# A change to a kernel

A Trainium2 kernel in raw Bass. Each change is traced through the code before it is run; then its result is given, and at the end why.

## The inputs

From the reference program:

~~~python
kernel_name = 'mk_cond_seq_d1_seqx_r4_557c2a'
_drawn_inputs = setup_inputs
def setup_inputs(seed: int=0):
    np.random.seed(seed)
    _w = jnp.asarray
    def _rec_inputs():
        import jax
        import jax.numpy as jnp
        _rk = jax.random.key(seed)
        x = -1.528e-05 + 0.9999 * jax.random.normal(jax.random.fold_in(_rk, 1), (64, 64, 512), jnp.float32)
        _lenS = 64 - jax.random.randint(jax.random.fold_in(_rk, 7), (64,), 0, max(1, 64 // 4) + 1, jnp.int32)
        _lenS2 = 64 - jax.random.randint(jax.random.fold_in(_rk, 8), (64,), 0, max(1, 64 // 4) + 1, jnp.int32)
        itok_B_1_2 = jax.random.randint(jax.random.fold_in(_rk, 11), (64,), 1, 3, jnp.int32)
        return (x, itok_B_1_2)
    x, itok_B_1_2 = _rec_inputs()
    def _L0_cond_setup():
        import jax, jax.numpy as jnp
        import numpy as np
        B, S, H = (8, 512, 512)
        BN = 256
        E = 3
        LN_EPS = 1e-05
        key = jax.random.key(seed)
        ks = jax.random.split(key, 8)
        stream = jax.random.randint(ks[0], (B,), 0, E, dtype=jnp.int32)
        hidden_states = jax.random.normal(ks[1], (B, S, H), dtype=jnp.float32)
        W_down = jax.random.normal(ks[2], (E, H, BN), dtype=jnp.float32) * 0.02
        b_down = jnp.zeros((E, BN), dtype=jnp.float32)
        W_up = jax.random.normal(ks[3], (E, BN, H), dtype=jnp.float32) * 0.02
        b_up = jnp.zeros((E, H), dtype=jnp.float32)
        ln_w = jnp.ones((E, H), dtype=jnp.float32)
        ln_b = jnp.zeros((E, H), dtype=jnp.float32)
        return {'stream': stream, 'hidden_states': hidden_states, 'W_down': W_down, 'b_down': b_down, 'W_up': W_up, 'b_up': b_up, 'ln_w': ln_w, 'ln_b': ln_b}
    _L0_cond_all = _L0_cond_setup()
    _L0_cond_in = {k: v for k, v in _L0_cond_all.items() if k in ('W_down', 'b_down', 'W_up', 'b_up', 'ln_w', 'ln_b')}
    del _L0_cond_all
    return {'x': x, 'itok_B_1_2': itok_B_1_2, 'L0_cond_W_down': _L0_cond_in['W_down'], 'L0_cond_b_down': _L0_cond_in['b_down'], 'L0_cond_W_up': _L0_cond_in['W_up'], 'L0_cond_b_up': _L0_cond_in['b_up'], 'L0_cond_ln_w': _L0_cond_in['ln_w'], 'L0_cond_ln_b': _L0_cond_in['ln_b']}
def setup_inputs(seed=0):
    import zlib
    import numpy as np
    out = dict(_drawn_inputs(seed))
    spreads = {'L0_cond_b_down': (0.0, 0.413),
     'L0_cond_b_up': (0.0, 0.1),
     'L0_cond_ln_w': (1.0, 0.2),
     'L0_cond_ln_b': (0.0, 0.1)}
    factors = {}
    for name, (base, spread) in spreads.items():
        noise = np.random.default_rng([zlib.crc32(name.encode()), seed]).standard_normal(out[name].shape)
        drawn = base * np.exp(spread * noise) if base else spread * noise
        out[name] = jnp.asarray(drawn.astype(out[name].dtype))
    for name, factor in factors.items():
        out[name] = (out[name] * factor).astype(out[name].dtype)
    return out
~~~

## The kernel

This version passes the check below. Lines that stand in the diff are not repeated here, as marked.

~~~python
from contextlib import ExitStack
import concourse.bass as bass
from concourse import mybir
F32 = mybir.dt.float32
F32R = mybir.dt.float32r
I32 = mybir.dt.int32
ALU = mybir.AluOpType
ACT = mybir.ActivationFunctionType
P = 128
LN_EPS = 1e-5
def adapter_program(nc, x, itok, w_down, b_down, w_up, b_up, ln_w, ln_b, out):
    B, S, H = x.shape
    E, _, BN = w_down.shape
    assert 2 * S == P and H % P == 0 and BN % P == 0 and B & (B - 1) == 0
# ... lines 15 to 20 stand in the diff
    assert RANGE * SLOTS < 2 ** 24
    TO_EVEN = 1.5 * 2 ** 24
    LAST = TILES - 2
    FAR = 8
    DEEP = 4
    PAR = 2
    UNROLL = FAR
    STORE_A_LAG = FAR + 8
# ... lines 29 to 35 stand in the diff
        def ps(name, shape, dt=F32):
            return ctx.enter_context(nc.psum_tensor(name, shape, dt))
        def sem(name):
# ... lines 39 to 47 stand in the diff
        batch_col = sb("batch_col", [B, 1])
        wd = sb("wd", [P, E, KH, BN])
        wd_hi = sb("wd_hi", [P, E * KH * BN], F32R)
        wd_lo = sb("wd_lo", [P, E * KH * BN], F32R)
        wu = sb("wu", [P, E, KB, H])
        wu_hi = sb("wu_hi", [P, E * KB * H], F32R)
        wu_lo = sb("wu_lo", [P, E * KB * H], F32R)
        bd_rows = sb("bd_rows", [P, E * BN])
        bu_rows = sb("bu_rows", [P, E * H])
        lnw_rows = sb("lnw_rows", [P, E * H])
# ... lines 58 to 65 stand in the diff
        count = sb("count", [B, E - 1])
        even_count = sb("even_count", [B, E - 1])
        behind = sb("behind", [B, E - 1])
        slots_before = sb("slots_before", [B, E - 1])
        ahead = sb("ahead", [B, 1])
        pos = sb("pos", [B, 1])
        code = sb("code", [B, 1])
        key_col = sb("key_col", [B, 1])
        onehot = sb("onehot", [B, SLOTS])
        zero_row = sb("zero_row", [1, SLOTS])
        key_filled = sb("key_filled", [1, 1 + SLOTS], I32)
        key_f = sb("key_f", [1, 1 + SLOTS])
        slot_batch = sb("slot_batch", [1, SLOTS], I32)
        slot_batch_f = sb("slot_batch_f", [1, SLOTS])
        slot_same = sb("slot_same", [1, SLOTS])
# ... lines 81 to 86 stand in the diff
        xT_lo = sb("xT_lo", [P, PAR, KH * P], F32R)
        hb = sb("hb", [P, PAR, BN])
        g = sb("g", [P, PAR, BN])
        gT_hi = sb("gT_hi", [P, PAR, KB * P], F32R)
        gT_lo = sb("gT_lo", [P, PAR, KB * P], F32R)
        r_stats = sb("r_stats", [P, DEEP, 6])
        r_mv = sb("r_mv", [P, DEEP, 2])
        var_eps = sb("var_eps", [P, DEEP])
        rstd = sb("rstd", [P, DEEP])
        scaled = sb("scaled", [P, DEEP, H])
        normed = sb("normed", [P, PAR, H])
        res = sb("res", [P, FAR, H])
        xT_ps = [ps(f"xT_ps{i}", [P, KH * P]) for i in range(PAR)]
        hg_ps = [ps(f"hg_ps{i}", [P, 2 * BN]) for i in range(PAR)]
        h_ps = [hg[:, 0:BN] for hg in hg_ps]
        gT_ps = [hg[:, BN:2 * BN] for hg in hg_ps]
        y_ps = [ps(f"y_ps{i}", [P, H]) for i in range(YBANKS)]
        key_ps = hg_ps[1]
        bd_banks = [y_ps[E][:], hg_ps[0][:, 0:E * BN - H]]
# ... lines 106 to 118 stand in the diff
        w_hi_ready = sem("w_hi_ready")
        wd_lo_ready = sem("wd_lo_ready")
        wu_lo_ready = sem("wu_lo_ready")
        x_in = [sem(f"x_in{i}") for i in range(FAR)]
        xT_ready = sem("xT_ready")
        xhi_ready = sem("xhi_ready")
        xlo_ready = sem("xlo_ready")
        h_ready = sem("h_ready")
        hb_ready = sem("hb_ready")
        g_ready = sem("g_ready")
        gT_ready = sem("gT_ready")
        ghi_ready = sem("ghi_ready")
        glo_ready = sem("glo_ready")
        y_ready = sem("y_ready")
        xb_ready = sem("xb_ready")
        spread = sem("spread")
        bd_ready = sem("bd_ready")
        bu_ready = sem("bu_ready")
        seeded = sem("seeded")
        stats_ready = sem("stats_ready")
        mv_ready = sem("mv_ready")
        var_ready = sem("var_ready")
        rstd_ready = sem("rstd_ready")
        scaled_ready = sem("scaled_ready")
        normed_ready = sem("normed_ready")
        res_ready = sem("res_ready")
        last_ready = sem("last_ready")
        stored = [sem(f"stored{i}") for i in range(FAR)]
        def ds(start, n):
            return bass.ds(start, n)
        def expert_of(eng, t):
            return nc.values_load(tile_expert[0:1, ds(t, 1)], engines=[eng.engine], min_val=0, max_val=E - 1,
                                  skip_runtime_bounds_check_because="the sort clamps the experts")
        def landed_count(t, c):
            return 32 * (t // FAR + 1) if isinstance(t, int) else t * (32 // FAR) + 32 - (32 // FAR) * (c % FAR)
        def tiles(eng, step, first, last):
            whole = (last + 1 - first) // UNROLL
            with eng.Fori(0, whole) as k:
                for c in range(UNROLL):
                    step(k * UNROLL + (first + c), (first + c) % UNROLL)
            for t in range(first + whole * UNROLL, last + 1):
                step(t, t % UNROLL)
        def from_tile(t, n):
            return not isinstance(t, int) or t >= n
        def exists(t):
            return not isinstance(t, int) or 0 <= t < TILES
        def rows_of(vector, rows):
# ... lines 166 to 174 stand in the diff
                                     wd_hi[:, part].bitcast(F32), ALU.subtract)
        def w_up_low(eng, e):
            part = slice(e * KB * H, (e + 1) * KB * H)
            return eng.tensor_tensor(wu_lo[:, part], wu[:, e, :, :].rearrange("p c n -> p (c n)"),
                                     wu_hi[:, part].bitcast(F32), ALU.subtract)
# ... lines 180 to 187 stand in the diff
            def entries(t, first, n):
                sp.reg_load(io_regs[:n], io_table[0:1, ds(3 * t + first, n)])
                return [sp.snap(reg, min_val=0, max_val=B - 1) for reg in io_regs[:n]]
            def load(t, c, batches):
                if from_tile(t, FAR):
                    sp.wait_ge(xT_ready, t - FAR + 1)
                    sp.wait_ge(xb_ready, t - FAR + 1)
                for half in range(2):
                    batch = x[ds(batches[half], 1), :, :].rearrange("a s h -> (a s) h")
                    sp.dma_start(x_sb[half * S:(half + 1) * S, c % FAR, :], batch).then_inc(x_in[c % FAR], 16)
            def store(t, c, batch):
                if isinstance(t, int) and t >= LAST:
                    sp.wait_ge(last_ready, t - LAST + 1)
                else:
# ... lines 202 to 214 stand in the diff
            for t in range(5, STORE_A_LAG):
                load(t, t, entries(t, 0, 2))
            sp.wait_ge(slots_ready, 3)
            def body(t, c):
                batch_a, batch_b, out_a = entries(t, 0, 3)
                load(t, c, (batch_a, batch_b))
                store(t - STORE_A_LAG, c - STORE_A_LAG, out_a)
            tiles(sp, body, STORE_A_LAG, TILES - 1)
            sp.reg_load(last_regs, slot_store[0:1, SLOTS - 2 * EARLY:SLOTS - 1])
            for t in range(TILES - STORE_A_LAG, TILES - EARLY):
                store(t, t, *entries(t + STORE_A_LAG, 2, 1))
            for i in range(EARLY):
                t = TILES - EARLY + i
                store(t, t, sp.snap(last_regs[2 * i], min_val=0, max_val=B - 1))
            for i in range(FAR):
                sp.wait_ge(stored[i], 32 * len(range(i, TILES, FAR)))
        @block.gpsimd
        def _(pool):
# ... lines 233 to 243 stand in the diff
            pool.affine_select(out=ident[:], in_=ident[:], compare_op=ALU.not_equal, fill=1.0, base=0,
                               pattern=[[-1, P]], channel_multiplier=1).then_inc(const_ready, 1)
            pool.wait_ge(slots_ready, 2)
            def add_bias(t, c):
                e = expert_of(pool, t)
                pool.wait_ge(x_in[c % FAR], landed_count(t, c))
                if from_tile(t, DEEP):
                    pool.wait_ge(seeded, t - DEEP + 1)
                pool.tensor_tensor(xb[:, c % DEEP, :], x_sb[:, c % FAR, :], bu_rows[:, ds(e * H, H)],
                                   ALU.add).then_inc(xb_ready, 1)
            def power(t, c):
                pool.wait_ge(var_ready, t + 1)
                pool.tensor_tensor(rstd[:, c % DEEP:c % DEEP + 1], var_eps[:, c % DEEP:c % DEEP + 1], half_neg[:],
                                   ALU.pow).then_inc(rstd_ready, 1)
            def shift(t, c):
                e = expert_of(pool, t)
                pool.wait_ge(normed_ready, t + 1)
                if from_tile(t, FAR):
                    pool.wait_ge(stored[c % FAR], landed_count(t - FAR, c))
                pool.tensor_tensor(res[:, c % FAR, :], normed[:, c % PAR, :], lnb_rows[:, ds(e * H, H)],
                                   ALU.add).then_inc(res_ready, 1)
            pool.wait_ge(bu_ready, E)
            for t in range(DEEP):
                add_bias(t, t)
            pool.wait_ge(lnb_in, 16)
            def body(t, c):
                if exists(t - 1):
                    shift(t - 1, c - 1)
                power(t, c)
                add_bias(t + DEEP, c + DEEP)
# ... lines 274 to 282 stand in the diff
        @block.scalar
        def _(act):
            act.dma_start(itok_all_i[:], rows_of(itok, B)).then_inc(itok_in, 16)
            for e in range(E):
                load_w_down(act, e)
            act.wait_ge(const_ready, 1)
            act.activation(gelu_junk[:], half_neg[:], ACT.Gelu)
            def place(t):
                return nc.values_load(slot_store[0:1, ds(2 * t + 1, 1)], engines=[act.engine], min_val=0,
                                      max_val=B - 1,
                                      skip_runtime_bounds_check_because="the DMA skips what is beyond B - 1")
            def store(t, c, batch=None):
                if batch is None:
                    batch = place(t)
                if isinstance(t, int) and t >= LAST:
                    act.wait_ge(last_ready, t - LAST + 1)
                else:
                    act.wait_ge(res_ready, t + 1)
                act.dma_start(out[ds(batch, 1), :, :].rearrange("a s h -> (a s) h"), res[S:P, c % FAR, :],
                              bounds_check="skip_entire_dma").then_inc(stored[c % FAR], 16)
            def x_hi(t, c):
                act.wait_ge(xT_ready, t + 1)
                act.copy(xT_hi[:, c % PAR, :], xT_ps[c % PAR][:]).then_inc(xhi_ready, 1)
            def gelu(t, c):
                act.wait_ge(hb_ready, t + 1)
                act.activation(g[:, c % PAR, :], hb[:, c % PAR, :], ACT.Gelu).then_inc(g_ready, 1)
            def g_hi(t, c):
                act.wait_ge(gT_ready, t + 1)
                act.copy(gT_hi[:, c % PAR, :], gT_ps[c % PAR]).then_inc(ghi_ready, 1)
            def seed(t, c):
                act.wait_ge(xb_ready, t + 1)
                if from_tile(t, YBANKS):
                    act.wait_ge(scaled_ready, t - YBANKS + 1)
                act.copy(y_ps[c % YBANKS][:], xb[:, c % DEEP, :]).then_inc(seeded, 1)
            def rescale(t, c):
                act.wait_ge(scaled_ready, t + 1)
                act.wait_ge(rstd_ready, t + 1)
                if from_tile(t, PAR):
                    act.wait_ge(res_ready, t - PAR + 1)
                act.activation(normed[:, c % PAR, :], scaled[:, c % DEEP, :], ACT.Copy,
                               scale=rstd[:, c % DEEP:c % DEEP + 1]).then_inc(normed_ready, 1)
            def wd_high(e):
                act.wait_ge(wd_in[e], 16)
                act.copy(wd_hi[:, e * KH * BN:(e + 1) * KH * BN],
                         wd[:, e, :, :].rearrange("p c n -> p (c n)")).then_inc(w_hi_ready, 1)
            def wu_high(e):
                act.wait_ge(wu_in[e], 16)
                act.copy(wu_hi[:, e * KB * H:(e + 1) * KB * H],
                         wu[:, e, :, :].rearrange("p c n -> p (c n)")).then_inc(w_hi_ready, 1)
            def keep_down_bias(part):
                act.wait_ge(spread, part + 1)
                n = bd_banks[part].shape[1]
                act.copy(bd_rows[:, part * H:part * H + n], bd_banks[part]).then_inc(bd_ready, 1)
# ... lines 336 to 357 stand in the diff
                    g_hi(t - 1, c - 1)
                if from_tile(t, STORE_B_LAG):
                    store(t - STORE_B_LAG, c - STORE_B_LAG)
                gelu(t, c)
                x_hi(t + 2, c + 2)
# ... lines 363 to 372 stand in the diff
            gelu(last - 1, last - 1)
            rescale(last - 4, last - 4)
            store(last - 7, last - 7)
            g_hi(last - 1, last - 1)
            seed(last, last)
            gelu(last, last)
            rescale(last - 3, last - 3)
            store(last - 6, last - 6)
            g_hi(last, last)
            rescale(last - 2, last - 2)
            store(last - 5, last - 5)
            store(last - 4, last - 4)
            store(last - 3, last - 3)
            for t, batch in zip(range(TILES - EARLY, TILES), last_places):
                store(t, t, batch)
        @block.vector
        def _(dve):
            steps = [0]
            def link(ins):
                steps[0] += 1
                ins.then_inc(sorting, 1)
# ... lines 394 to 414 stand in the diff
            dve.tensor_scalar(key_col[:], pos[:], float(RANGE), code[:], ALU.mult, ALU.add)
            dve.tensor_scalar(onehot[:], slot_row[:], pos[:], None, ALU.is_equal).then_inc(key_ready, 1)
            dve.wait_ge(key_ready, 2)
            link(dve.tensor_tensor_scan(key_filled[:, 1:1 + SLOTS], key_ps[0:1, 0:SLOTS], zero_row[:], 0.0,
                                        ALU.max, ALU.max))
# ... lines 420 to 427 stand in the diff
            link(dve.tensor_tensor(slot_same[:], key_f[:, 1:1 + SLOTS], key_f[:, 0:SLOTS], ALU.is_equal))
# ... lines 429 to 443 stand in the diff
                                  ALU.subtract).then_inc(xlo_ready, 1)
            def down_bias(t, c, e=None):
                if e is None:
                    e = expert_of(dve, t)
                dve.wait_ge(h_ready, t + 1)
                dve.tensor_tensor(hb[:, c % PAR, :], h_ps[c % PAR], bd_rows[:, ds(e * BN, BN)],
                                  ALU.add).then_inc(hb_ready, 1)
            def g_lo(t, c):
                dve.wait_ge(ghi_ready, t + 1)
                dve.tensor_tensor(gT_lo[:, c % PAR, :], gT_ps[c % PAR], gT_hi[:, c % PAR, :].bitcast(F32),
                                  ALU.subtract).then_inc(glo_ready, 1)
            def stats(t, c):
                dve.wait_ge(y_ready, t + 1)
                dve.bn_stats(r_stats[:, c % DEEP, :], y_ps[c % YBANKS][:]).then_inc(stats_ready, 1)
            def mean_var(t, c):
                dve.bn_aggr(r_mv[:, c % DEEP, :], r_stats[:, c % DEEP, :]).then_inc(mv_ready, 1)
            def variance(t, c):
                dve.wait_ge(mv_ready, t + 1)
                dve.tensor_scalar(var_eps[:, c % DEEP:c % DEEP + 1], r_mv[:, c % DEEP, 1:2], LN_EPS, None,
                                  ALU.add).then_inc(var_ready, 1)
            def scale(t, c, e=None):
                if e is None:
                    e = expert_of(dve, t)
                if isinstance(t, int) and t == 0:
                    dve.wait_ge(lnw_in, 16)
                dve.wait_ge(mv_ready, t + 1)
                if from_tile(t, DEEP):
                    dve.wait_ge(normed_ready, t - DEEP + 1)
                dve.scalar_tensor_tensor(out=scaled[:, c % DEEP, :], in0=y_ps[c % YBANKS][:],
                                         scalar=r_mv[:, c % DEEP, 0:1], in1=lnw_rows[:, ds(e * H, H)],
                                         op0=ALU.subtract, op1=ALU.mult).then_inc(scaled_ready, 1)
            def shift_last(t, e):
                dve.wait_ge(scaled_ready, t + 1)
                dve.wait_ge(rstd_ready, t + 1)
                dve.wait_ge(stored[t % FAR], landed_count(t - FAR, t))
                dve.scalar_tensor_tensor(out=res[:, t % FAR, :], in0=scaled[:, t % DEEP, :],
                                         scalar=rstd[:, t % DEEP:t % DEEP + 1], in1=lnb_rows[:, ds(e * H, H)],
                                         op0=ALU.mult, op1=ALU.add).then_inc(last_ready, 1)
            def wu_low(e):
                dve.wait_ge(w_hi_ready, E + e + 1)
                w_up_low(dve, e).then_inc(wu_lo_ready, 1)
            x_lo(0, 0)
            wu_low(0)
# ... lines 487 to 497 stand in the diff
                    stats(t - 1, c - 1)
                if exists(t):
                    g_lo(t, c)
                if exists(t - 1):
                    dve.wait_ge(stats_ready, t)
                if exists(t + 1):
                    down_bias(t + 1, c + 1, near[3])
                if exists(t - 1):
                    mean_var(t - 1, c - 1)
                if exists(t - 1):
                    variance(t - 1, c - 1)
                if exists(t + 2):
                    x_lo(t + 2, c + 2)
                if exists(t - 1):
                    scale(t - 1, c - 1, near[1])
# ... lines 513 to 518 stand in the diff
            g_lo(last, last)
            dve.wait_ge(stats_ready, last)
            mean_var(last - 1, last - 1)
            variance(last - 1, last - 1)
            scale(last - 1, last - 1, e_last[1])
            stats(last, last)
# ... lines 525 to 532 stand in the diff
            pe.wait_ge(key_ready, 1)
            pe.matmul(key_ps[0:1, 0:SLOTS], key_col[:], onehot[:], start=True, stop=True).then_inc(key_ready, 1)
# ... lines 535 to 564 stand in the diff
                        mm = pe.matmul(h, x_half[:, c % PAR, k * P:(k + 1) * P], w_half[:, ds(w0 + k * BN, BN)],
                                       start=(w_half is wd_hi and x_half is xT_hi and k == 0),
                                       stop=(x_half is xT_lo and k == KH - 1))
                mm.then_inc(h_ready, 1)
            def transpose_g(t, c):
                pe.wait_ge(g_ready, t + 1)
                for k in range(KB):
                    mm = pe.transpose(gT_ps[c % PAR][:, k * P:(k + 1) * P], g[:, c % PAR, k * P:(k + 1) * P], ident[:])
                mm.then_inc(gT_ready, 1)
            def up(t, c, e):
# ... lines 575 to 584 stand in the diff
                    for k in range(KB):
                        mm = pe.matmul(y_ps[c % YBANKS][:], g_half[:, c % PAR, k * P:(k + 1) * P],
                                       w_half[:, ds(w0 + k * H, H)], start=False,
                                       stop=(n == 2 and k == KB - 1), skip_group_check=True)
                mm.then_inc(y_ready, 1)
# ... lines 590 to 596 stand in the diff
            e0, e1 = experts_from(0)
            transpose_g(0, 0)
            down(1, 1, e1)
            transpose_x(2, 2)
            up(0, 0, e0)
            transpose_x(3, 3)
            def body(t, c):
                e_up, e_down = experts_from(t)
                transpose_g(t, c)
                down(t + 1, c + 1, e_down)
                if exists(t + 3):
                    transpose_x(t + 3, c + 3)
                up(t, c, e_up)
            body(1, 1)
# ... lines 611 to 617 stand in the diff
        'L0_cond_ln_b']
def kernel(**inputs):
    import numpy as _np
    import concourse.bacc as _bacc
    from concourse import mybir as _mybir
    from concourse.bass_utils import run_bass_kernel_spmd as _run
    nc = _bacc.Bacc("TRN2", target_bir_lowering=False, num_devices=1)
    arrays, args = {}, []
    for name in _INS:
        a = _np.ascontiguousarray(inputs[name])
        arrays[f"in_{name}_dram"] = a
        args.append(nc.dram_tensor(f"in_{name}_dram", a.shape, _mybir.dt.from_np(a.dtype), kind="ExternalInput").ap())
    shape = inputs['x'].shape
    args.append(nc.dram_tensor("out_dram", shape, _mybir.dt.float32, kind="ExternalOutput").ap())
    adapter_program(nc, *args)
    r = _run(nc, [arrays], core_ids=[0])
    return r.results[0]["out_dram"]
~~~

## The check

Each version is built for the chip and then run in the instruction-level simulator with its race detector on. The run must end, and the outputs must be finite and agree with the reference within bounds. A version can fail by a data race, a semaphore race, a deadlock, NaN or inf, wrong values, a read of memory that it has not written, or a refusal by the build. The simulator fills memory that was never written with NaN and refuses most reads of bytes that still belong to an earlier tile. The race detector takes semaphore waits and drains, with what follows from them, as order. Queue order serves between TensorE's matmuls and transposes, except in the row-tile case below; on another engine it does not order a compute instruction's write after an earlier compute instruction's read, whatever the distance. It also counts as data races, when nothing orders them, two engines on one PSUM bank and 32-partition quadrant, reads included; two matmuls from different row tiles of one tiling mode into one bank and quadrant; and two Pool instructions in which different Q7 cores both read or both write the same 16 partitions, the cores being counted from each operand's start partition. A wait on an engine's compute instruction covers its earlier compute instructions. Most reads of SBUF or PSUM bytes last written under another tensor's name are refused, padding included.

## Change 1, to the kernel above

~~~diff
--- before.py
+++ after.py
@@ -15,6 +15,7 @@
     assert E == 3
     KH = H // P
     KB = BN // P
+    B_ROWS = E + E * H // BN
     TILES = (B + E - 1) // 2
     SLOTS = 2 * TILES
     RANGE = 1 << (E * B - 1).bit_length()
@@ -29,7 +30,7 @@
     STORE_B_LAG = 6
     YBANKS = 4
     EARLY = 3
-    WARM_UPS_AFTER = 5
+    WARM_UPS_BEFORE, WARM_UPS_AFTER = 3, 1
     with ExitStack() as ctx:
         def sb(name, shape, dt=F32):
             return ctx.enter_context(nc.sbuf_tensor(name, shape, dt))
@@ -39,9 +40,11 @@
             return ctx.enter_context(nc.semaphore(name))
         ident = sb("ident", [P, P])
         half_neg = sb("half_neg", [P, 1])
-        ones_row = sb("ones_row", [1, P])
-        bd_flat = sb("bd_flat", [1, E * BN])
-        bu_flat = sb("bu_flat", [1, E * H])
+        top_row = sb("top_row", [1, E], I32)
+        biases = sb("biases", [B_ROWS, BN])
+        biases_hi = sb("biases_hi", [B_ROWS, BN], F32R)
+        biases_lo = sb("biases_lo", [B_ROWS, BN], F32R)
+        pick = sb("pick", [B_ROWS, B_ROWS, P], F32R)
         gelu_junk = sb("gelu_junk", [P, 1])
         before = sb("before", [B, B])
         slot_row = sb("slot_row", [B, SLOTS])
@@ -58,8 +61,8 @@
         lnb_rows = sb("lnb_rows", [P, E * H])
         itok_all_i = sb("itok_all_i", [B, B], I32)
         itok_all = sb("itok_all", [B, B])
+        itok_own_i = sb("itok_own_i", [B, 1], I32)
         itok_own = sb("itok_own", [B, 1])
-        own_only = sb("own_only", [B, B])
         same_before = sb("same_before", [B, B])
         rank = sb("rank", [B, 1])
         of_expert = sb("of_expert", [B, E - 1, B])
@@ -81,6 +84,7 @@
         slot_store = sb("slot_store", [1, SLOTS], I32)
         io_table = sb("io_table", [1, 3 * (TILES + STORE_A_LAG)], I32)
         tile_expert = sb("tile_expert", [1, TILES], I32)
+        up_down = sb("up_down", [1, 2 * TILES], I32)
         x_sb = sb("x_sb", [P, FAR, H])
         xb = sb("xb", [P, DEEP, H])
         xT_hi = sb("xT_hi", [P, PAR, KH * P], F32R)
@@ -106,13 +110,14 @@
         itok_in = sem("itok_in")
         wd_in = [sem(f"wd_in{e}") for e in range(E)]
         wu_in = [sem(f"wu_in{e}") for e in range(E)]
-        bd_in = sem("bd_in")
-        bu_in = sem("bu_in")
+        biases_in = sem("biases_in")
         lnw_in = sem("lnw_in")
         lnb_in = sem("lnb_in")
         const_raw = sem("const_raw")
         const_ready = sem("const_ready")
-        ones_ready = sem("ones_ready")
+        pick_ready = sem("pick_ready")
+        biases_hi_ready = sem("biases_hi_ready")
+        biases_lo_ready = sem("biases_lo_ready")
         sorting = sem("sorting")
         key_ready = sem("key_ready")
         slots_ready = sem("slots_ready")
@@ -166,9 +171,10 @@
             flat = vector if len(vector.shape) == 1 else vector.rearrange("e n -> (e n)")
             return flat.rearrange("(a n) -> a n", a=1).broadcast_to([rows, flat.shape[0]])
         def load_w_down(eng, e):
-            eng.dma_start(wd[:, e, :, :], w_down[e].rearrange("(c p) n -> p c n", p=P)).then_inc(wd_in[e], 16)
-        def load_w_up(eng, e):
-            eng.dma_start(wu[:, e, :, :], w_up[e].rearrange("(c p) n -> p c n", p=P)).then_inc(wu_in[e], 16)
+            eng.dma_start(wd[:, e, :, :], w_down[e].rearrange("(p c) n -> p c n", p=P)).then_inc(wd_in[e], 16)
+        def load_w_up(eng, slot, e):
+            eng.dma_start(wu[:, slot, :, :], w_up[ds(e, 1), :, :].rearrange("a (c p) n -> p (a c) n", p=P)).then_inc(
+                wu_in[slot], 16)
         def w_down_low(eng, e):
             part = slice(e * KH * BN, (e + 1) * KH * BN)
             return eng.tensor_tensor(wd_lo[:, part], wd[:, e, :, :].rearrange("p c n -> p (c n)"),
@@ -180,8 +186,9 @@
         block = ctx.enter_context(nc.Block())
         @block.sync
         def _(sp):
-            sp.dma_start(bd_flat[:], rows_of(b_down, 1)).then_inc(bd_in, 16)
-            sp.dma_start(bu_flat[:], rows_of(b_up, 1)).then_inc(bu_in, 16)
+            sp.dma_start(itok_own_i[:], itok.rearrange("(p a) -> p a", a=1)).then_inc(itok_in, 16)
+            sp.dma_start(biases[0:E, :], b_down).then_inc(biases_in, 16)
+            sp.dma_start(biases[E:B_ROWS, :], b_up.rearrange("e (a n) -> (e a) n", n=BN)).then_inc(biases_in, 16)
             sp.wait_ge(slots_ready, 1)
             last_regs = [sp.alloc_register(f"last{i}") for i in range(2 * EARLY - 1)]
             io_regs = [sp.alloc_register(f"io{i}") for i in range(3)]
@@ -202,13 +209,16 @@
                     sp.wait_ge(res_ready, t + 1)
                 sp.dma_start(out[ds(batch, 1), :, :].rearrange("a s h -> (a s) h"), res[0:S, c % FAR, :],
                              bounds_check="skip_entire_dma").then_inc(stored[c % FAR], 16)
+            def entries_and_expert(t):
+                sp.reg_load(io_regs, io_table[0:1, ds(3 * t, 3)])
+                return ([sp.snap(reg, min_val=0, max_val=B - 1) for reg in io_regs[:2]],
+                        sp.snap(io_regs[2], min_val=0, max_val=E - t))
             load(0, 0, entries(0, 0, 2))
-            load_w_up(sp, 0)
-            load_w_up(sp, 1)
-            load(1, 1, entries(1, 0, 2))
-            load_w_up(sp, 2)
-            load(2, 2, entries(2, 0, 2))
-            load(3, 3, entries(3, 0, 2))
+            sp.wait_ge(slots_ready, 2)
+            for t in range(1, E + 1):
+                batches, e = entries_and_expert(t)
+                load_w_up(sp, t - 1, e + (t - 1))
+                load(t, t, batches)
             sp.dma_start(lnw_rows[:], rows_of(ln_w, P)).then_inc(lnw_in, 16)
             load(4, 4, entries(4, 0, 2))
             sp.dma_start(lnb_rows[:], rows_of(ln_b, P)).then_inc(lnb_in, 16)
@@ -233,11 +243,11 @@
             pool.memset(ident[:], 0.0).then_inc(const_raw, 1)
             pool.memset(before[:], 0.0).then_inc(const_raw, 1)
             pool.memset(half_neg[:], -0.5).then_inc(const_ready, 1)
-            pool.memset(ones_row[:], 1.0).then_inc(ones_ready, 1)
             pool.iota(slot_row[:], pattern=[[1, SLOTS]], base=0, channel_multiplier=0,
                       allow_small_or_imprecise_dtypes=True).then_inc(const_ready, 1)
             pool.iota(batch_col[:], pattern=[[0, 1]], base=0, channel_multiplier=1,
                       allow_small_or_imprecise_dtypes=True).then_inc(const_ready, 1)
+            pool.iota(top_row[:], pattern=[[-1, E]], base=E - 1, channel_multiplier=0).then_inc(const_ready, 1)
             pool.wait_ge(const_raw, 2)
             pool.affine_select(out=before[:], in_=before[:], compare_op=ALU.is_ge, fill=1.0, base=0,
                                pattern=[[1, B]], channel_multiplier=-1).then_inc(const_ready, 1)
@@ -274,9 +284,10 @@
             for t in range(FAR + 1):
                 body(t, t)
             tiles(pool, body, FAR + 1, TILES - 1 - DEEP)
-            for t in range(TILES - DEEP, LAST):
-                shift(t - 1, t - 1)
-                power(t, t)
+            shift(LAST - 3, LAST - 3)
+            power(LAST - 2, LAST - 2)
+            shift(LAST - 2, LAST - 2)
+            power(LAST - 1, LAST - 1)
             power(LAST, LAST)
             shift(LAST - 1, LAST - 1)
             power(LAST + 1, LAST + 1)
@@ -336,22 +347,26 @@
             def keep_up_bias(e):
                 act.wait_ge(spread, len(bd_banks) + e + 1)
                 act.copy(bu_rows[:, e * H:(e + 1) * H], y_ps[e][:]).then_inc(bu_ready, 1)
-            wd_high(0)
-            wd_high(1)
-            keep_down_bias(0)
-            keep_down_bias(1)
-            wd_high(2)
+            act.wait_ge(const_ready, 6)
+            act.copy(pick[:], ident[0:B_ROWS, 0:B_ROWS].unsqueeze(2).broadcast_to([B_ROWS, B_ROWS, P])).then_inc(
+                pick_ready, 1)
+            act.wait_ge(biases_in, 32)
+            act.copy(biases_hi[:], biases[:]).then_inc(biases_hi_ready, 1)
+            for e in range(E):
+                wd_high(e)
+            for part in range(len(bd_banks)):
+                keep_down_bias(part)
             for e in range(E):
                 keep_up_bias(e)
             x_hi(0, 0)
             wu_high(0)
             x_hi(1, 1)
+            gelu(0, 0)
             wu_high(1)
-            gelu(0, 0)
-            wu_high(2)
             g_hi(0, 0)
             seed(0, 0)
             x_hi(2, 2)
+            wu_high(2)
             def body(t, c):
                 seed(t, c)
                 if from_tile(t, 2):
@@ -363,10 +378,10 @@
                 if from_tile(t, 3):
                     rescale(t - 3, c - 3)
             act.wait_ge(slots_ready, 3)
-            last_places = [place(t) for t in range(TILES - EARLY, TILES)]
             for t in range(1, STORE_B_LAG + 2):
                 body(t, t)
             tiles(act, body, STORE_B_LAG + 2, TILES - 3)
+            last_places = [place(t) for t in range(TILES - EARLY, TILES)]
             last = TILES - 1
             g_hi(last - 2, last - 2)
             seed(last - 1, last - 1)
@@ -394,21 +409,19 @@
                 dve.wait_ge(sorting, steps[0])
             dve.memset(key_filled[0:1, 0:1], -1)
             dve.memset(zero_row[:], 0.0)
-            dve.wait_ge(const_ready, 5)
-            dve.wait_ge(itok_in, 16)
+            dve.wait_ge(const_ready, 6)
+            dve.wait_ge(itok_in, 32)
+            dve.tensor_scalar(itok_own[:], itok_own_i[:], 0.0, float(E - 1), ALU.max, ALU.min)
             link(dve.tensor_scalar(itok_all[:], itok_all_i[:], 0.0, float(E - 1), ALU.max, ALU.min))
-            link(dve.scalar_tensor_tensor(out=own_only[:], in0=itok_all[:], scalar=1.0, in1=ident[0:B, 0:B],
-                                          op0=ALU.mult, op1=ALU.mult, accum_out=itok_own[:]))
-            dve.scalar_tensor_tensor(out=same_before[:], in0=itok_all[:], scalar=itok_own[:], in1=before[:],
-                                     op0=ALU.is_equal, op1=ALU.mult, accum_out=rank[:])
+            for e in range(E - 1):
+                dve.tensor_scalar(of_expert[:, e, :], itok_all[:], float(e), None, ALU.is_equal, ALU.add,
+                                  accum_out=count[:, e:e + 1])
             for e in range(E - 1):
                 dve.tensor_scalar(behind[:, e:e + 1], itok_own[:], float(e + 1), None, ALU.is_ge)
-            for e in range(E - 1):
-                last = dve.tensor_scalar(of_expert[:, e, :], itok_all[:], float(e), None, ALU.is_equal, ALU.add,
-                                         accum_out=count[:, e:e + 1])
-            link(last)
+            dve.tensor_scalar(code[:], itok_own[:], float(B), batch_col[:], ALU.mult, ALU.add)
+            link(dve.scalar_tensor_tensor(out=same_before[:], in0=itok_all[:], scalar=itok_own[:], in1=before[:],
+                                          op0=ALU.is_equal, op1=ALU.mult, accum_out=rank[:]))
             link(dve.tensor_scalar(even_count[:], count[:], 0.5, TO_EVEN, ALU.add, ALU.add))
-            dve.tensor_scalar(code[:], itok_own[:], float(B), batch_col[:], ALU.mult, ALU.add)
             link(dve.scalar_tensor_tensor(out=slots_before[:], in0=even_count[:], scalar=-TO_EVEN, in1=behind[:],
                                           op0=ALU.add, op1=ALU.mult, accum_out=ahead[:]))
             link(dve.tensor_tensor(pos[:], rank[:], ahead[:], ALU.add))
@@ -420,8 +433,14 @@
             io_view = io_table[:].rearrange("p (t n) -> p t n", n=3)
             dve.tensor_scalar(io_view[:, 0:TILES, 0:2], key_filled[:, 1:1 + SLOTS].rearrange("p (t n) -> p t n", n=2),
                               B - 1, None, ALU.bitwise_and).then_inc(slots_ready, 1)
-            dve.tensor_scalar(tile_expert[:], key_filled[:, 1:1 + SLOTS:2], B.bit_length() - 1, RANGE // B - 1,
-                              ALU.logical_shift_right, ALU.bitwise_and).then_inc(slots_ready, 1)
+            first_expert = tile_expert[:, 0:1].broadcast_to([1, E])
+            link(dve.tensor_scalar(tile_expert[:], key_filled[:, 1:1 + SLOTS:2], B.bit_length() - 1, RANGE // B - 1,
+                                   ALU.logical_shift_right, ALU.bitwise_and))
+            dve.tensor_tensor(io_view[:, 1:1 + E, 2], first_expert, top_row[:], ALU.min)
+            pair_view = up_down[:].rearrange("p (t n) -> p t n", n=2)
+            dve.tensor_tensor(pair_view[:, :, 0], tile_expert[:], tile_expert[:, 0:1].broadcast_to([1, TILES]),
+                              ALU.subtract)
+            dve.tensor_copy(pair_view[:, 0:TILES - 1, 1], tile_expert[:, 1:TILES]).then_inc(slots_ready, 1)
             dve.tensor_copy(key_f[:], key_filled[:])
             link(dve.tensor_scalar(slot_batch[:], key_filled[:, 1:1 + SLOTS], B - 1, None, ALU.bitwise_and))
             link(dve.tensor_copy(slot_batch_f[:], slot_batch[:]))
@@ -429,15 +448,17 @@
             link(dve.scalar_tensor_tensor(out=slot_store[:], in0=slot_same[:], scalar=float(B), in1=slot_batch_f[:],
                                      op0=ALU.mult, op1=ALU.add))
             dve.tensor_copy(io_view[:, STORE_A_LAG:, 2], slot_store[:, 0:SLOTS:2]).then_inc(slots_ready, 1)
-            dve.wait_ge(slots_ready, 3)
-            e_last = [expert_of(dve, TILES - 1 - i) for i in range(EARLY)]
             near_regs = [dve.alloc_register(f"near{i}") for i in range(4)]
             def experts_near(t):
                 dve.reg_load(near_regs, tile_expert[0:1, ds(t - 2, 4)])
                 return [dve.snap(reg, min_val=0, max_val=E - 1) for reg in near_regs]
+            dve.wait_ge(biases_hi_ready, 1)
+            dve.tensor_tensor(biases_lo[:], biases[:], biases_hi[:].bitcast(F32), ALU.subtract).then_inc(
+                biases_lo_ready, 1)
             for e in range(E):
                 dve.wait_ge(w_hi_ready, e + 1)
                 w_down_low(dve, e).then_inc(wd_lo_ready, 1)
+            dve.wait_ge(slots_ready, 2)
             def x_lo(t, c):
                 dve.wait_ge(xhi_ready, t + 1)
                 dve.tensor_tensor(xT_lo[:, c % PAR, :], xT_ps[c % PAR][:], xT_hi[:, c % PAR, :].bitcast(F32),
@@ -487,11 +508,11 @@
             dve.wait_ge(bd_ready, len(bd_banks))
             down_bias(0, 0)
             x_lo(1, 1)
+            g_lo(0, 0)
             wu_low(1)
-            g_lo(0, 0)
-            wu_low(2)
             down_bias(1, 1)
             x_lo(2, 2)
+            wu_low(2)
             def body(t, c):
                 near = experts_near(t) if from_tile(t, 2) and exists(t + 1) else [None] * 4
                 if exists(t - 1):
@@ -513,6 +534,7 @@
             for t in range(1, 6):
                 body(t, t % UNROLL)
             tiles(dve, body, 6, TILES - 3)
+            e_last = [expert_of(dve, TILES - 1 - i) for i in range(2)]
             body(TILES - 2, TILES - 2)
             last = TILES - 1
             stats(last - 1, last - 1)
@@ -525,8 +547,8 @@
             dve.wait_ge(stats_ready, last + 1)
             mean_var(last, last)
             variance(last, last)
+            scale(last, last, e_last[0])
             shift_last(last - 1, e_last[1])
-            scale(last, last, e_last[0])
             shift_last(last, e_last[0])
         @block.tensor
         def _(pe):
@@ -535,30 +557,39 @@
             def warm_up(times):
                 for _ in range(times):
                     pe.matmul(h_ps[1][:, 0:P], ident[:], ident[:], start=True, stop=True)
-            def spread_row(bank, row):
-                pe.matmul(bank, ones_row[:], row, start=True, stop=True).then_inc(spread, 1)
-            pe.wait_ge(ones_ready, 1)
-            pe.wait_ge(bd_in, 16)
-            spread_row(bd_banks[0], bd_flat[0:1, 0:H])
-            spread_row(bd_banks[1], bd_flat[0:1, H:E * BN])
-            pe.wait_ge(bu_in, 16)
+            def spread_row(bank, n, row):
+                for part in (biases_hi, biases_lo):
+                    mm = pe.matmul(bank[:, n * BN:(n + 1) * BN], pick[:, row, :], part[:],
+                                   start=(n == 0 and part is biases_hi), stop=(part is biases_lo), skip_group_check=True)
+                return mm
+            warm_up(WARM_UPS_BEFORE)
+            pe.wait_ge(pick_ready, 1)
+            pe.wait_ge(biases_lo_ready, 1)
+            spread_row(bd_banks[0], 0, 0)
+            spread_row(bd_banks[0], 1, 1).then_inc(spread, 1)
+            spread_row(bd_banks[1], 0, 2).then_inc(spread, 1)
             for e in range(E):
-                spread_row(y_ps[e][:], bu_flat[0:1, e * H:(e + 1) * H])
+                spread_row(y_ps[e], 0, E + 2 * e)
+                spread_row(y_ps[e], 1, E + 2 * e + 1).then_inc(spread, 1)
             expert_regs = [pe.alloc_register(f"expert{i}") for i in range(2)]
             def experts_from(t):
-                pe.reg_load(expert_regs, tile_expert[0:1, ds(t, 2)])
+                pe.reg_load(expert_regs, up_down[0:1, ds(2 * t, 2)])
                 return [pe.snap(reg, min_val=0, max_val=E - 1) for reg in expert_regs]
+            def up_slot(t):
+                pe.reg_load(expert_regs[:1], up_down[0:1, ds(2 * t, 1)])
+                return pe.snap(expert_regs[0], min_val=0, max_val=E - 1)
             def transpose_x(t, c):
                 pe.wait_ge(x_in[c % FAR], landed_count(t, c))
                 for k in range(KH):
-                    chunk = slice(k * P, (k + 1) * P)
-                    mm = pe.transpose(xT_ps[c % PAR][:, chunk], x_sb[:, c % FAR, chunk], ident[:])
+                    mm = pe.transpose(xT_ps[c % PAR][:, k * P:(k + 1) * P], x_sb[:, c % FAR, k::KH], ident[:])
                 mm.then_inc(xT_ready, 1)
             def down(t, c, e):
                 w0 = e * (KH * BN)
                 pe.wait_ge(xhi_ready, t + 1)
                 h = h_ps[c % PAR]
                 for x_half, w_half in ((xT_hi, wd_hi), (xT_hi, wd_lo), (xT_lo, wd_hi)):
+                    if isinstance(t, int) and t == 0 and w_half is wd_lo:
+                        pe.wait_ge(wd_lo_ready, E)
                     if x_half is xT_lo:
                         pe.wait_ge(xlo_ready, t + 1)
                     for k in range(KH):
@@ -575,10 +606,14 @@
                 w0 = e * (KB * H)
                 pe.wait_ge(ghi_ready, t + 1)
                 if isinstance(t, int) and t == 0:
+                    pe.wait_ge(w_hi_ready, E + 1)
+                if isinstance(t, int) and t == 1:
                     pe.wait_ge(w_hi_ready, 2 * E)
                 pe.wait_ge(seeded, t + 1)
                 for n, (g_half, w_half) in enumerate(((gT_hi, wu_hi), (gT_hi, wu_lo), (gT_lo, wu_hi))):
                     if isinstance(t, int) and t == 0 and n == 1:
+                        pe.wait_ge(wu_lo_ready, 1)
+                    if isinstance(t, int) and t == 1 and n == 1:
                         pe.wait_ge(wu_lo_ready, E)
                     if g_half is gT_lo:
                         pe.wait_ge(glo_ready, t + 1)
@@ -590,7 +625,7 @@
             pe.wait_ge(slots_ready, 2)
             transpose_x(0, 0)
             warm_up(WARM_UPS_AFTER)
-            pe.wait_ge(wd_lo_ready, E)
+            pe.wait_ge(w_hi_ready, E)
             pe.wait_ge(bd_ready, len(bd_banks))
             down(0, 0, expert_of(pe, 0))
             transpose_x(1, 1)
@@ -611,7 +646,7 @@
             tiles(pe, body, 2, TILES - 4)
             body(TILES - 3, TILES - 3)
             body(TILES - 2, TILES - 2)
-            e_up = expert_of(pe, TILES - 1)
+            e_up = up_slot(TILES - 1)
             transpose_g(TILES - 1, TILES - 1)
             up(TILES - 1, TILES - 1, e_up)
 _INS = ['x', 'itok_B_1_2', 'L0_cond_W_down', 'L0_cond_b_down', 'L0_cond_W_up', 'L0_cond_b_up', 'L0_cond_ln_w',
~~~

### Trace

1. Hunks in order, what each alters.
   - B_ROWS = 3 + 3·512/256 = 9; WARM_UPS_BEFORE = 3 and WARM_UPS_AFTER = 1 replace 5.
   - ones_row, bd_flat, bu_flat and own_only go; top_row, biases, biases_hi, biases_lo, pick, itok_own_i and up_down come, with semaphores biases_in, pick_ready, biases_hi_ready and biases_lo_ready.
   - w_down loads as `(p c)`; w_up loads by a run-time expert into a slot.
   - SP loads itok_own_i and biases; `entries_and_expert` feeds the w_up loads.
   - Pool: iota top_row joins const_ready; tail loop unrolled.
   - ACT: pick, biases_hi, reordered highs, late last_places.
   - DVE: sort reordered, io_view column 2, up_down, biases_lo, reordered lows, late e_last, scale before shift_last.
   - PE: warm_up before the spreads, two-part spread_row, strided transpose_x, moved weight waits, up_slot.

2. Semaphore totals. const_ready now gets half_neg, slot_row, batch_col, top_row, before, ident: 6. DVE and ACT wait for 6; ACT's `const_ready, 1` still meets half_neg, Pool's first increment. itok_in gets 16 from ACT and 16 from SP, and the wait is for the full 32. biases_in likewise totals 32. These counts admit no partial landing.

3. Do the w_up slots match the experts? The scan makes tile_expert ascend. top_row is 2, 1, 0; `min(first, E-1-i)` goes to io_view rows 1..3, column 2. With first = 1: t = 1 loads expert 1 into slot 0; t = 2 loads min(1,1)+1 = 2 into slot 1; t = 3 loads 0+2 = 2 into slot 2. Slot = expert − first, as `pair_view[:, :, 0]` computes. The bound E − t holds in each case. The second column, tile_expert[t+1], serves down. Its last entry is unwritten, but `up_slot` reads one element at 2·32 only.

4. Are those tables written before they are read? SP and PE wait for slots_ready 2, which sits on the tensor_copy after all the writes; a wait on a compute instruction covers the engine's earlier compute instructions. The later slot_store copy touches io_view rows from 16 on, clear of rows 1..3.

5. Sort reorder. itok_own and itok_all precede one `link` wait; count, behind and code follow it; the second `link` sits on same_before, which covers them all. even_count then reads a finished count. slots_before reads behind after the same wait. Closed.

6. Bias spread. pick[:, row, :] is 9×128 of ones in one row, and biases_hi/lo are 9×256, so each product puts one bias row on 128 partitions. Bank 0 of bd_banks: start on n = 0 hi clears the bits over the bank, n = 1 then overwrites clear columns and its lo adds. The Trainium skill's PSUM page describes this idiom as legal for disjoint columns. spread reaches 2 after the bd parts and 5 after the bu parts, matching `part + 1` and `len(bd_banks) + e + 1`. biases_lo waits for biases_hi_ready, and PE for biases_lo_ready.

7. Strided chunks. `x_sb[:, c % FAR, k::KH]` puts element 4p + k on partition p for chunk k, and `(p c)` puts the same row of w_down there. The contraction matches.

8. Could the moved waits deadlock? up(0) needs w_hi 4 and wu_lo 1, slot 0 only; tile 0's slot is 0. up(1) needs 6 and 3. ACT reaches wu_high(2) after x_hi(2), which needs transpose_x(2), which PE issues before up(0). DVE's wu_low(1) follows g_lo(0), whose ghi comes after ACT's wu_high(1). No cycle appears. down(0) waits for wd_lo 3 before its second pass.

9. The new `warm_up(WARM_UPS_BEFORE)`. Question: what does it overwrite, and when? It writes `pe.matmul(h_ps[1][:, 0:P], ident[:], ident[:], start=True, stop=True)`. h_ps[1] is `hg_ps[1][:, 0:BN]`, so the target is columns 0..127 of hg_ps[1], all 128 partitions. The declaration `key_ps = hg_ps[1]` names the same bank. SLOTS = 2·33 = 66, so the sort result lives in partition 0, columns 0..65: inside the warm-up output.

10. Order on PE. The first statements of the block are `pe.wait_ge(key_ready, 1)` and the matmul `key_ps[0:1, 0:SLOTS] ... .then_inc(key_ready, 1)`. They stand directly after `def _(pe):` and before the definition of warm_up. Next PE issues three warm-up matmuls, and only then `pe.wait_ge(pick_ready, 1)`. Between the key matmul and the first warm-up there is no wait.

11. The reader. DVE does `dve.wait_ge(key_ready, 2)` and then the scan that reads `key_ps[0:1, 0:SLOTS]`. key_ready 2 fires when the key matmul completes, so it orders the key write before the scan. Nothing orders the scan before the warm-ups: PE waits on no `sorting` or slots_ready value there. The key_ready 1 wait concerns onehot, earlier than the scan. pick_ready comes from ACT and stands after the warm-ups anyway.

12. Was this ordered in the previous code? There the matmuls after the key went to y_ps and hg_ps[0], and warm_up(5) came after `pe.wait_ge(slots_ready, 2)`, which DVE raises after the scan. That wait still guards the one remaining warm-up, but not the three new ones. The PSUM page in the Trainium skill also states that a TensorE write and a VectorE read on one bank and quadrant at once are a collision. Here the bytes themselves overlap, partition 0, columns 0..65.

13. Remaining tail. DVE now issues scale(last) before shift_last(last − 1); shift_last still waits for scaled_ready and rstd_ready. e_last is reduced to two, read after slots_ready. last_places moves after the steady loop and reads slot_store behind slots_ready 3. These close.

14. Weighing: slot, bias, table and wait changes hold. The early warm-ups write the PSUM bytes that the DVE scan reads with no semaphore between, on every schedule. If the run continued, the identity product could replace the sort keys and give wrong values, but the unordered pair should be reported first. The forecast is a data race on hg_ps[1] between a warm-up matmul and the sort's scan.

Verdict before the run: it fails with a data race (chance of passing: 4 in 100).

### Result

The version failed with a data race.

~~~text
PsumBankConflict: PSUM bank conflict (core 0): DVE READ(hg_ps1) and the earlier PE WRITE(hg_ps1) both use PSUM bank 3, partitions 0-31, and nothing orders them: the earlier instruction is PE instruction #4 and engine DVE is only synchronized with PE instructions through #1.
Prior Instruction I-3020 :  PE Matmult out=[dt.float32@hg_ps1_set:[[512, 128], [1, 128]]] in=[dt.float32@ident_set:[[128, 128], [1, 128]], dt.float32@ident_set:[[128, 128], [1, 128]]] start_tensor_calc=True stop_tensor_calc=True tile_size=(128, 128) tile_position=(0, 0) 
Current Instruction I-2297 : DVE TensorScalarPtr wait:S[key_ready]>=2 out=[dt.int32@key_filled_set+1:[[67, 1], [1, 66]]] in=[dt.float32@hg_ps1_set:[[512, 1], [1, 66]], 0, dt.float32@zero_row_set:[[66, 1], [1, 66]]] op0=AluOpType.max reverse0=False op1=AluOpType.max reverse1=False apply_transpose=False is_tensor_scalar_addr=False is_scalar_tensor_tensor=True is_tensor_tensor_scan=True negate_second_output=False  update:S[sorting]++1
~~~

## Trying a fix

Steps 9 to 12 found it: PE instruction #4, I-3020, is a `warm_up` matmul into hg_ps1, bank 3, and DVE I-2297 is the scan behind `key_ready` 2, synchronized only through PE #1. The warm-ups need a bank idle that early; `xT_ps[1]` has no reader until `x_hi(1, 1)`.

~~~diff
--- before.py
+++ after.py
@@ -557,5 +557,5 @@
             def warm_up(times):
                 for _ in range(times):
-                    pe.matmul(h_ps[1][:, 0:P], ident[:], ident[:], start=True, stop=True)
+                    pe.matmul(xT_ps[1][:, 0:P], ident[:], ident[:], start=True, stop=True)
             def spread_row(bank, n, row):
                 for part in (biases_hi, biases_lo):
~~~

The scan's bank is no longer written by the early warm-ups. In `xT_ps[1]` both warm-up groups precede `transpose_x(1, 1)` in PE's queue, which overwrites their columns, and ACT reads only after `xT_ready` 2. `ident` is ready through `key_ready` 1, behind DVE's wait for `const_ready` 6. No count or space total changes. The remaining risk is a second fault in the large change that the first stop hid; steps 2 to 8 and 13 make that unlikely. Chance of passing: 88 in 100.

The patched version passed the check.

The pass confirms that the early warm-ups no longer meet the scan's bank, and in the simulator the rest of the change holds with it; the patched version was not run on a chip. The patch cures the fault, adds no wait and gives up no part of the change. It also moves the late warm-up, which stood safely behind `slots_ready` 2. No other printed place needs mending.

## Why change 1 failed

The deciding rule is that two engines on one PSUM bank and 32-partition quadrant need order, reads included. It comes from the check, and the PSUM page of the Trainium skill has the same rule for the chip. Before the change, `pe.wait_ge(slots_ready, 2)` held every warm-up until after the scan.

A chip could be harmed as well: the page gives `PSUM_COLLISION` for overlapping access, and a warm-up that lands before the scan overwrites the keys with identity values (not run).

The trace in hindsight. The forecast was right. Steps 9 to 11 decided it and hold: the shared bank, the missing wait before the warm-ups, and `key_ready` 2 covering only the key matmul. Step 12 rightly names the earlier protection. The recount gives TILES = 33, SLOTS = 66, B_ROWS = 9, six `const_ready` increments and `spread` 5, as the trace uses them. The wrong values of step 14 were not run.

To carry over. When a matmul is moved earlier on TensorE, look up every other name of the PSUM bank it writes, and check that waits or drains, direct or through other engines, still order it against each read or write of that bank and the same 32-partition quadrants by another engine.
